# A change to a kernel

A Trainium2 kernel in raw Bass. Each change is traced through the code before it is run; then its result is given, and at the end why.

## The inputs

The reference program's inputs, by name, type and shape:

~~~text
x: float32 [32, 128, 512]
cond_1024: float32 [32, 512]
itok_BxS_2_50255: int32 [32, 128]
L0_cond_router_w: float32 [8, 512]
L0_cond_router_t_w: float32 [8, 512]
L0_cond_router_bias: float32 [8]
L0_cond_sw1: float32 [1024, 512]
L0_cond_sw3: float32 [1024, 512]
L0_cond_sw2: float32 [512, 1024]
L0_cond_rw1: float32 [8, 256, 512]
L0_cond_rw2: float32 [8, 512, 256]
L0_ffn_Wp1: float32 [512, 128]
L0_ffn_bp1: float32 [128]
L0_ffn_Wp2: float32 [128, 8]
L0_ffn_bp2: float32 [8]
L0_ffn_W1: float32 [8, 512, 1024]
L0_ffn_b1: float32 [8, 1024]
L0_ffn_W2: float32 [8, 1024, 512]
L0_ffn_b2: float32 [8, 512]
L0_ffn_Wo: float32 [512, 512]
L0_ffn_bo: float32 [512]
L1_cond_time_maa_k: float32 [512]
L1_cond_time_maa_r: float32 [512]
L1_cond_w_recept: float32 [512, 512]
L1_cond_w_key: float32 [16, 512, 1024]
L1_cond_w_value: float32 [16, 1024, 512]
L1_ffn_wf: float32 [512, 512]
L1_ffn_uf: float32 [512, 512]
L1_ffn_bf: float32 [512]
L1_ffn_wi: float32 [512, 512]
L1_ffn_ui: float32 [512, 512]
L1_ffn_bi: float32 [512]
L1_ffn_wc: float32 [512, 512]
L1_ffn_uc: float32 [512, 512]
L1_ffn_bc: float32 [512]
L1_ffn_wo: float32 [512, 512]
L1_ffn_uo: float32 [512, 512]
L1_ffn_bo: float32 [512]
L1_ffn_in_c: float32 [512]
~~~

## The kernel

This version passes the check below. Parts that the changes do not touch are left out, as marked.

~~~python
import concourse.bass as bass
from concourse import mybir
from contextlib import ExitStack
FP32 = mybir.dt.float32
FP32R = mybir.dt.float32r
BF16 = mybir.dt.bfloat16
I32 = mybir.dt.int32
U32 = mybir.dt.uint32
ALU = mybir.AluOpType
ACT = mybir.ActivationFunctionType
AX = mybir.AxisListType.X
P = 128
NB = 32
NTOK = NB * P
D = 512
DC = D // P
# ... lines 17 to 22 left out
CAP = NTOK // EH
# ... lines 24 to 39 left out
def wait_for(eng, sem, n):
    if isinstance(n, int) and n <= 0:
        return
    eng.wait_ge(sem, n)
def wait_apart(eng, sem, n):
    if isinstance(n, int) and n <= 0:
        return
    eng.wait_ge(sem, n)
    eng.nop(nofuse=True)
def software_pipeline(eng, tiles, stages, unroll=1):
    depth = max(lag for lag, _ in stages)
    head = -(-(depth + unroll) // unroll) * unroll
    def step(j, par, block=None):
        for lag, stage in stages:
            i = j - lag
            n = (par - lag) % unroll
            if not isinstance(i, int):
                stage(*((i, n, block + (par - lag - n) // unroll) if unroll > 1 else (i,)))
            elif 0 <= i < tiles:
                stage(*((i, n, i // unroll) if unroll > 1 else (i,)))
    for j in range(head):
        step(j, j % unroll)
    with eng.Fori(head // unroll, tiles // unroll) as block:
        for par in range(unroll):
            step(block * unroll + par, par, block)
    for j in range(tiles, tiles + depth):
        step(j, j % unroll)
def straight(tiles, stages):
    for j in range(tiles + max(lag for lag, _ in stages)):
        for lag, stage in stages:
            if 0 <= j - lag < tiles:
                stage(j - lag)
def product(pe, out, a, w, first, last):
    (a_hi, a_lo), (w_hi, w_lo) = a, w
    pe.matmul(out, a_hi, w_hi, start=first, stop=False, skip_group_check=True)
    pe.matmul(out, a_hi, w_lo, start=False, stop=False, skip_group_check=True)
    return pe.matmul(out, a_lo, w_hi, start=False, stop=last, skip_group_check=True)
# ... lines 77 to 90 left out
def stage_shared(nc, ins, d, keep):
# ... lines 92 to 111 left out
    with ExitStack() as ctx:
        right = lambda n, s, t=FP32: ctx.enter_context(nc.sbuf_tensor("s1_" + n, s, t, side="right"))
        sb = lambda n, s, t=FP32: ctx.enter_context(nc.sbuf_tensor("s1_" + n, s, t))
        ps = lambda n, s, t=FP32: ctx.enter_context(nc.psum_tensor("s1_" + n, s, t))
        S = sems(nc, ctx, "s1_", "const hash_const late_const ~x_in0 ~x_in1 logits_t logits_sum logits bias_ps bias "
                 "half_in00 half_in01 half_in10 half_in11 w_in0 w_in1 "
                 "w_hi w_lo ones sig dve pe_rank ~rec_out zeroed ~zero_out ~route ~tile_in0 ~tile_in1 ~tile_in2 ~tile_in3 "
                 "rw_in0 rw_in1 rw_in2 rw_in3 rw_in4 rw_hi "
                 "xt_in xt_hi xt_lo gu silu hmul h_hi h_lo mm2 o_ready ~o_out0 ~o_out1 one_hot list_ps list_sum hash_members hash_total_read hash_rank_read "
                 "rank_read members rec_done part_in0 part_in1 part_hi part_lo ~part_out0 ~part_out1")
# ... lines 122 to 139 left out
        before = sb("before", [P, P], BF16)
# ... lines 141 to 186 left out
        NG, NG0 = 3, 2
        gate_ps = [ps(f"gate{n}", [P, TG, P]) for n in range(NG)]
        up_ps = [ps(f"up{n}", [P, TG, P]) for n in range(NG)]
        first_ps = ps("first", [P, D])
# ... lines 191 to 271 left out
        def _(act):
# ... lines 273 to 279 left out
            def x_hi(g):
# ... lines 281 to 288 left out
            def split_columns(half, layer):
                act.wait_ge(S[f"half_in{half}{layer}"], 16)
                for k in range(0, DC, 2):
                    act.activation(w_hi[:, layer * DC + k:layer * DC + k + 2, half * D:(half + 1) * D],
                                   columns[half][layer][:, k:k + 2], ACT.Copy).then_inc(S["w_hi"], 1)
            def split_down(q):
                for n in range(2):
                    act.wait_ge(S[f"w_in{n}"], q * 16 + 16)
                    act.activation(d_hi[:, q * 2 + n, :], w_raw[:, n, :], ACT.Copy).then_inc(S["w_hi"], 1)
            def part_hi(v):
# ... lines 299 to 302 left out
                act.activation(part[v % 2][:, 0].bitcast(FP32R), w_raw[:, v % 2], ACT.Copy).then_inc(S["part_hi"], 1)
            def chunks(g):
                banks = NG if g else NG0
                for c in range(HC + 1):
# ... lines 307 to 317 left out
                    if c > 0:
                        act.wait_ge(S["hmul"], g * HC + c)
                        wait_for(act, S["mm2"], g * TG)
                        act.activation(ht_hi[:, c - 1], h[:, (c - 1) % 2], ACT.Copy).then_inc(S["h_hi"], 1)
# ... lines 322 to 325 left out
            def routed_hi(e):
                act.wait_ge(S["gu"], G * HC)
                act.wait_ge(S[f"rw_in{e}"], 16)
                act.activation(keep["w"][:, e, :, 0], keep["w_raw"][e][:, :, 1], ACT.Copy).then_inc(S["rw_hi"], 1)
            def o_out(g):
                for m in range(TG):
# ... lines 332 to 339 left out
                    act.activation(o_sb[:, m % 2], o_ps[m % 2][:], ACT.Copy, scale=1.0 / 3.0).then_inc(S["o_ready"], 1)
# ... lines 341 to 353 left out
        def _(dve):
# ... lines 355 to 370 left out
            def x_lo(g):
                dve.wait_ge(S["xt_hi"], g + 1)
                dve.tensor_tensor(xt_lo[:], x_raw, xt_hi[:], ALU.subtract).then_inc(S["xt_lo"], 1)
            def split_columns(half, layer):
                for k in range(0, DC, 2):
                    u, c = slice(layer * DC + k, layer * DC + k + 2), slice(half * D, (half + 1) * D)
                    dve.wait_ge(S["w_hi"], half * DC + layer * 2 + k // 2 + 1)
                    dve.tensor_tensor(w_lo[:, u, c], columns[half][layer][:, k:k + 2], w_hi[:, u, c],
                                      ALU.subtract).then_inc(S["w_lo"], 1)
            def split_down(q):
                for n in range(2):
                    u = 8 + q * 2 + n
                    dve.wait_ge(S["w_hi"], u + 1)
                    dve.tensor_tensor(d_lo[:, u - 8, :], w_raw[:, n, :], d_hi[:, u - 8, :],
                                      ALU.subtract).then_inc(S["w_lo"], 1)
# ... lines 386 to 391 left out
            def part_lo(v):
                dve.wait_ge(S["part_hi"], v + 1)
                dve.tensor_tensor(part[v % 2][:, 1].bitcast(FP32R), w_raw[:, v % 2], part[v % 2][:, 0].bitcast(FP32R),
                                  ALU.subtract).then_inc(S["part_lo"], 1)
# ... lines 396 to 450 left out
            def gates():
# ... lines 452 to 524 left out
            def hidden(g, c):
# ... lines 526 to 532 left out
                if c > 0:
                    dve.wait_ge(S["h_hi"], g * HC + c)
                    dve.tensor_tensor(ht_lo[:, c - 1], h[:, (c - 1) % 2], ht_hi[:, c - 1],
                                      ALU.subtract).then_inc(S["h_lo"], 1)
# ... lines 537 to 539 left out
            dve.wait_ge(S["const"], 16 * n_const)
# ... lines 541 to 615 left out
        def _(pe):
# ... lines 617 to 663 left out
            def down(g, lists=0):
                first = isinstance(g, int) and g == 0
# ... lines 666 to 683 left out
            pe.wait_ge(S["const"], 16 * n_const)
# ... lines 685 to 725 left out
def stage_routed(nc, ins, d, keep):
    with ExitStack() as ctx:
        sb = lambda n, s, t=FP32: ctx.enter_context(nc.sbuf_tensor("s2_" + n, s, t))
        ps = lambda n, s, t=FP32: ctx.enter_context(nc.psum_tensor("s2_" + n, s, t))
        S = sems(nc, ctx, "s2_", "w_in5 w_in6 w_in7 w_hi w_lo wo_in0 wo_in1 wo_hi wo_lo tx x_hi x_lo mm1 "
# ... lines 731 to 742 left out
        right = lambda n, s, t=FP32: ctx.enter_context(nc.sbuf_tensor("s2_" + n, s, t, side="right"))
        NI = 4
        x_hi = sb("x_hi", [P, 2, DC, P], FP32R)
        x_lo = sb("x_lo", [P, 2, DC, P], FP32R)
# ... lines 747 to 792 left out
        def _(sp):
# ... lines 794 to 798 left out
            for dst, src in ((wp1[:], ins["wp1"]), (wp2[:], ins["wp2"]), (bp1[:], ins["bp1"]),
                             (bp2[:], ins["bp2"].partition_broadcast(NB)), (number[:], ins["c_eight"]),
                             (batch_no[:], ins["c_batch"])):
                sp.dma_start(dst, src).then_inc(S["params_in"], 16)
# ... lines 803 to 805 left out
            def load(i):
                if i == WO_AT[0] + DC - 1:
                    sp.wait_ge(S["wo_lo"], DC)
                    sp.dma_start(wo_raw[:], ins["square"][1]).then_inc(S["wo_in1"], 16)
                if i == WO_AT[1] + DC - 1:
                    sp.wait_ge(S["wo_lo"], 2 * DC)
# ... lines 812 to 814 left out
                if i == CHECKED[0] - 4:
                    sp.wait_ge(S["ordered"], 1)
                    for dst, src in (("bo", "bo"), ("maa_k", "maa_k"), ("maa_r", "maa_r")):
                        sp.dma_start(keep["s4_" + dst][:], ins[src].partition_broadcast(P)).then_inc(S["s4_params_in"], 16)
# ... lines 819 to 843 left out
        def _(pool):
            for i in range(NI, RT):
# ... lines 846 to 849 left out
                if i == ER + 2 * NI + 2 + CHOICE:
                    pool.wait_ge(S["rec_in"], 16)
                    pool.wait_ge(S["wo_lo"], 2 * DC)
# ... lines 853 to 859 left out
        def _(act):
            def x_hi_(i):
                act.wait_ge(S["tx"], i + 1)
                wait_for(act, S["mm1"], i - 1)
                act.activation(x_hi[:, i % 2], tx_ps[i % 2][:], ACT.Copy).then_inc(S["x_hi"], 1)
# ... lines 865 to 868 left out
            def h_hi(i):
                act.wait_ge(S["th"], i + 1)
                wait_for(act, S["mm2"], i - 1)
                act.activation(ht_hi[:, i % 2], th_ps[i % 2], ACT.Copy).then_inc(S["h_hi"], 1)
            def o_copy(i):
                act.wait_ge(S["mm2"], i + 1)
                wait_for(act, S[f"o_out{i % NI}"], i // NI * 16)
                act.activation(o_sb[:, i % NI], o_ps[i % 2][:], ACT.Copy).then_inc(S["o_ready"], 1)
            def late_hi(i):
                n = i - LATE_AT
                if 0 <= n < len(LATE):
                    e, layer = LATE[n]
                    act.wait_ge(S[f"w_in{e}"], 16)
                    act.activation(w[:, e, layer, 0], w_raw[e][:, layer, 1], ACT.Copy).then_inc(S["w_hi"], 1)
            def wo_hi(i):
                if i in wo_piece:
# ... lines 885 to 887 left out
                    act.activation(keep["wo_hi"][:, m, k], quarter(wo_raw)[:, k], ACT.Copy).then_inc(S["wo_hi"], 1)
# ... lines 889 to 901 left out
        def _(dve):
# ... lines 903 to 910 left out
            def x_lo_(i):
                dve.wait_ge(S["x_hi"], i + 1)
                dve.tensor_tensor(x_lo[:, i % 2], tx_ps[i % 2][:], x_hi[:, i % 2], ALU.subtract).then_inc(S["x_lo"], 1)
            def h_lo(i):
                dve.wait_ge(S["h_hi"], i + 1)
                dve.tensor_tensor(ht_lo[:, i % 2], th_ps[i % 2], ht_hi[:, i % 2], ALU.subtract).then_inc(S["h_lo"], 1)
            def late_lo(i):
                n = i - LATE_AT
                if 0 <= n < len(LATE):
                    e, layer = LATE[n]
                    dve.wait_ge(S["w_hi"], n + 1)
                    dve.tensor_tensor(w[:, e, layer, 1], w_raw[e][:, layer, 1], w[:, e, layer, 0],
                                      ALU.subtract).then_inc(S["w_lo"], 1)
            def wo_lo(i):
                if i in wo_piece:
                    m, k = wo_piece[i]
                    dve.wait_ge(S["wo_hi"], DC * m + k + 1)
                    dve.tensor_tensor(keep["wo_lo"][:, m, k], quarter(wo_raw)[:, k], keep["wo_hi"][:, m, k],
                                      ALU.subtract).then_inc(S["wo_lo"], 1)
            new, rank, halves = turn_f[:, 0], turn_f[:, 1], turn_f[:, 2:4]
            run_no, later, is_last = run_f[:, 0], run_f[:, 1], run_f[:, 2]
            def combine():
                dve.wait_ge(S["params_in"], 16 * 6)
# ... lines 934 to 1014 left out
        def _(pe):
# ... lines 1016 to 1023 left out
            def turn_x(i):
                pe.wait_ge(E[f"tile_in{i % NI}"], i // NI * 16 + 16)
                wait_for(pe, S["x_lo"], i - 1)
                for k in range(DC):
                    mm = pe.transpose(tx_ps[i % 2][:, k], x[:, i % NI, k * P:(k + 1) * P], ident[:])
                mm.then_inc(S["tx"], 1)
            def up(i):
                pe.wait_ge(S["x_lo"], i + 1)
# ... lines 1032 to 1080 left out
def stage_ffn(nc, ins, d, keep):
    with ExitStack() as ctx:
        sb = lambda n, s, t=FP32: ctx.enter_context(nc.sbuf_tensor("s4_" + n, s, t))
        ps = lambda n, s, t=FP32: ctx.enter_context(nc.psum_tensor("s4_" + n, s, t))
        S = sems(nc, ctx, "s4_", "rec_in1 hrec_in0 hrec_in1 ~routed1_in ~routed2_in b1_in b2_in "
                 "w1_in0 w1_in1 w2_in00 w2_in01 w2_in10 w2_in11 "
                 "part_y y base x_plus_y ty y_hi y_lo h_ps h_add gelu th h_hi "
                 "h_lo mm2 z_add tz z_hi z_lo mmo x1 x1_out prev_in dx k_part xk r_part xr ~xk_sent txr xr_hi "
                 "xr_lo mmr r_ready ~r_out hashed_in hashed_hi")
        R = keep["routed"]
        S = S | {n: R["s4_" + n] for n in ("rec_in0", "shared_in", "x_in", "params_in", "first_w10", "first_w11", "first_w20", "first_w21")}
# ... lines 1092 to 1096 left out
        right = lambda n, s, t=FP32: ctx.enter_context(nc.sbuf_tensor("s4_" + n, s, t, side="right"))
# ... lines 1098 to 1113 left out
        right("first", [P, (CHOICE_BYTES + FIRST_BYTES) // 4])
        shared, bo, maa_k, maa_r = (keep["s4_" + n] for n in ("shared", "bo", "maa_k", "maa_r"))
# ... lines 1116 to 1127 left out
        wo_hi, wo_lo = keep["wo_hi"], keep["wo_lo"]
# ... lines 1129 to 1149 left out
        def _(sp):
# ... lines 1151 to 1168 left out
            def load_b1(i, n, turn):
                e, new = expert(sp, i), is_new(sp, i)
                wait_apart(sp, S["h_add"], 2 * i)
                sp.dma_start(b1[:], ins["b1"][e].partition_broadcast(P), cond=new).then_inc(S["b1_in"], 16)
            def load_b2(i, n, turn):
                e, new = expert(sp, i), is_new(sp, i)
                wait_apart(sp, S["z_add"], i)
                sp.dma_start(b2[:], ins["b2"][e].partition_broadcast(P), cond=new).then_inc(S["b2_in"], 16)
# ... lines 1177 to 1194 left out
            software_pipeline(sp, NB, [(0, load_rec), (2, load_b2), (1, load_b1), (3, store_x1), (2, load_hashed),
# ... lines 1196 to 1198 left out
        def _(pool):
# ... lines 1200 to 1209 left out
            def add_base(i, n, turn):
# ... lines 1211 to 1216 left out
                pool.tensor_tensor(base[:, n], base_part[:], bo[:], ALU.add).then_inc(S["base"], 1)
            def mix(i, n, turn):
                if not (isinstance(i, int) and i == NB - 1):
                    pool.wait_ge(S["prev_in"], i * 48 + 48)
                    pool.tensor_tensor(dx[:], prev[:], x1[:], ALU.subtract).then_inc(S["dx"], 1)
# ... lines 1222 to 1235 left out
            software_pipeline(pool, NB, [(0, gather), (1, add_base), (3, mix)], 2)
        @block.scalar
        def _(act):
            def load_w1(i, n, turn):
# ... lines 1240 to 1251 left out
                first = isinstance(i, int) and i == 0
                run = 0 if first else i - 1
# ... lines 1254 to 1270 left out
                def stage(i, n, turn):
                    act.wait_ge(S["h_add"], 2 * i + m + 1)
                    wait_for(act, S["th"], 2 * i + m - 1)
                    act.activation(h[:, m], h_pre[:, m], ACT.Gelu).then_inc(S["gelu"], 1)
                return stage
            def h_hi(m):
                def stage(i, n, turn):
                    act.wait_ge(S["th"], 2 * i + m + 1)
                    wait_for(act, S["mm2"], i)
                    act.activation(ht_hi[:, m * DC:(m + 1) * DC], th_ps[m][:], ACT.Copy).then_inc(S["h_hi"], 1)
                return stage
            def part_hi(dst, src, turned, used, per, name):
                def stage(i, n, turn):
                    act.wait_ge(S[turned], i + 1)
                    wait_for(act, S[used], per * i)
                    act.activation(dst[:], src[:], ACT.Copy).then_inc(S[name], 1)
                return stage
            def hashed_hi(i, n, turn):
                if isinstance(i, int) and i == NB - 1:
                    act.wait_ge(S["hashed_in"], 16)
                    for c in range(DC):
                        act.activation(keep["w1_hi"][:, c], keep["w1_raw"][:, c], ACT.Copy).then_inc(S["hashed_hi"], 1)
            def copy_r(i, n, turn):
                act.wait_ge(S["mmr"], i + 1)
                wait_for(act, S["r_out"], i * 16)
                act.activation(r[:], r_ps, ACT.Copy).then_inc(S["r_ready"], 1)
            software_pipeline(act, NB, [
# ... lines 1298 to 1301 left out
        def _(dve):
            def h_add(m):
                def stage(i, n, turn):
                    dve.wait_ge(S["h_ps"], 2 * i + m + 1)
                    if m == 0:
                        dve.wait_ge(S["b1_in"], i * 16 + 16)
                    wait_for(dve, S["gelu"], 2 * i + m - 1)
                    dve.tensor_tensor(h_pre[:, m], h_ps[m][:], b1[:, m * D:(m + 1) * D],
                                      ALU.add).then_inc(S["h_add"], 1)
                return stage
            def h_lo(m):
                def stage(i, n, turn):
                    dve.wait_ge(S["h_hi"], 2 * i + m + 1)
                    dve.tensor_tensor(ht_lo[:, m * DC:(m + 1) * DC], th_ps[m][:], ht_hi[:, m * DC:(m + 1) * DC],
                                      ALU.subtract).then_inc(S["h_lo"], 1)
                return stage
            def part_lo(dst, src, hi, hi_done, name):
                def stage(i, n, turn):
                    dve.wait_ge(S[hi_done], i + 1)
                    dve.tensor_tensor(dst[:], src[:], hi[:], ALU.subtract).then_inc(S[name], 1)
# ... lines 1322 to 1345 left out
            def last_mix(i, n, turn):
                if isinstance(i, int) and i == NB - 1:
                    dve.wait_ge(S["prev_in"], NB * 48)
                    dve.wait_ge(S["xk"], NB - 1)
                    dve.tensor_tensor(dx[:], prev[:], x1[:], ALU.subtract).then_inc(S["dx"], 1)
# ... lines 1351 to 1360 left out
            def hashed_lo(i, n, turn):
                if isinstance(i, int) and i == NB - 1:
                    for c in range(DC):
                        dve.wait_ge(S["hashed_hi"], c + 1)
                        dve.tensor_tensor(keep["w1_lo"][:, c], keep["w1_raw"][:, c], keep["w1_hi"][:, c], ALU.subtract)
            software_pipeline(dve, NB, [
# ... lines 1367 to 1371 left out
        def _(pe):
# ... lines 1373 to 1377 left out
            def up(m):
                def stage(i, n, turn):
                    if m == 0:
                        pe.wait_ge(S["y_lo"], i + 1)
                    wait_for(pe, S["h_add"], 2 * i + m - 1)
                    for k in range(DC):
                        if m == 0 and k % 2 == 0:
                            if isinstance(i, int) and i == 0:
                                pe.wait_ge(S[f"first_w1{k // 2}"], 16 * 2 * len(CHECKED))
                            else:
                                pe.wait_ge(S[f"w1_in{k // 2}"], i * 16)
                        mm = product(pe, h_ps[m][:], (y_hi[:, k], y_lo[:, k]),
                                     (weights("up", 0, k, m), weights("up", 1, k, m)), k == 0, k == DC - 1)
                    mm.then_inc(S["h_ps"], 1)
                return stage
            def turn_h(m):
                def stage(i, n, turn):
                    pe.wait_ge(S["gelu"], 2 * i + m + 1)
                    wait_for(pe, S["h_lo"], 2 * i + m - 1)
                    if m == 0:
                        wait_for(pe, S["r_ready"], min(i - 3, NB) if isinstance(i, int) else i - 3)
                    for k in range(DC):
                        mm = pe.transpose(th_ps[m][:, k], h[:, m, k * P:(k + 1) * P], ident[:])
                    mm.then_inc(S["th"], 1)
                return stage
            def turn(src, ready, dst, free, free_lag, name):
                def stage(i, n, turn):
                    pe.wait_ge(S[ready], i + 1)
                    wait_for(pe, S[free], min(i - free_lag, NB) if isinstance(i, int) else i - free_lag)
                    for k in range(DC):
                        mm = pe.transpose(dst[:, k], src[:, k * P:(k + 1) * P], ident[:])
                    mm.then_inc(S[name], 1)
                return stage
            def down(i, n, turn):
                wait_for(pe, S["z_add"], i)
                for k in range(HC):
# ... lines 1414 to 1419 left out
                    mm = product(pe, z_ps[:], (ht_hi[:, k], ht_lo[:, k]),
# ... lines 1421 to 1423 left out
            def square(out, m, parts, name):
                for k in range(DC):
                    mm = product(pe, out, (parts[0][:, k], parts[1][:, k]), (wo_hi[:, m, k], wo_lo[:, m, k]),
# ... lines 1427 to 1436 left out
            software_pipeline(pe, NB, [
# ... lines 1438 to 1440 left out
def stage_hashed(nc, ins, d, keep):
    with ExitStack() as ctx:
        sb = lambda n, s, t=FP32: ctx.enter_context(nc.sbuf_tensor("s5_" + n, s, t))
        ps = lambda n, s, t=FP32: ctx.enter_context(nc.psum_tensor("s5_" + n, s, t))
        S = sems(nc, ctx, "s5_", "x_in0 x_in1 w1_in w2_in w1_hi w1_lo w2_hi w2_lo tx0 tx1 x_hi0 x_hi1 x_lo0 x_lo1 "
                 "g_in g_hi g_lo h_ps pos relu h_hi h_lo mm2 o_ready0 o_ready1 ~o_out0 ~o_out1 "
                 "rec_in r_in c_in c_turned c_hi u_in u_hi u_lo u_again_in")
# ... lines 1448 to 1455 left out
        keep["c_hi"] = ahead("c_hi", [P, DC, P], 3 * D + 2 * UNITS * HS, FP32R)
        keep["c_lo"] = ahead("c_lo", [P, DC, P], 4 * D + 2 * UNITS * HS, FP32R)
        u, first_c, first_r, first_rec = keep["u"], keep["c"], keep["r"], keep["rec"]
        right = lambda n, s, t=FP32: ctx.enter_context(nc.sbuf_tensor("s5_" + n, s, t, side="right"))
# ... lines 1460 to 1465 left out
        x_hi = right("x_hi", [P, DC, CAP], FP32R)
# ... lines 1467 to 1469 left out
        x_lo = right("x_lo", [P, DC, CAP], FP32R)
# ... lines 1471 to 1489 left out
        def _(sp):
            def load_x(m):
                def stage(e):
                    if isinstance(e, int) and e == 0:
                        sp.wait_ge(F["xk_sent"], 16 * NB)
                    wait_for(sp, S[f"tx{m}"], e)
                    sp.dma_start(x[:, m], d["hash_in"][bass.ds(e * CAP + m * P, P)]).then_inc(S[f"x_in{m}"], 16)
                return stage
            def load_w(name, raw):
                def stage(e):
                    if name == "w1" and isinstance(e, int) and e == 0:
                        return
                    wait_for(sp, S[name + "_lo"], (e - done[name]) * DC)
                    sp.dma_start(raw[:], ins[name + "h"][e]).then_inc(S[name + "_in"], 16)
                return stage
            def store(m):
                def stage(e):
                    sp.wait_ge(S[f"o_ready{m}"], e + 1)
                    sp.dma_start(d["hash_out"][bass.ds(e * CAP + m * P, P)], o_sb[m][:]).then_inc(S[f"o_out{m}"], 16)
                return stage
            def load_ahead(e):
                if isinstance(e, int) and e == EH - 1:
# ... lines 1512 to 1516 left out
                    sp.dma_start(first_c[:], ins["in_c"].partition_broadcast(P)).then_inc(S["c_in"], 16)
# ... lines 1518 to 1526 left out
            software_pipeline(sp, EH, [(0, load_w("w1", w1_raw)), (0, load_x(0)), (0, load_x(1)), (2, store(1)),
# ... lines 1528 to 1533 left out
        def _(act):
            def split_w(name, raw, hi, used, per, c0, c1):
                def stage(e):
                    if isinstance(e, int) and e < done[name]:
                        return
                    if c0 == 0:
                        act.wait_ge(S[name + "_in"], (e - done[name]) * 16 + 16)
                        wait_for(act, S[used], e * per)
                    for c in range(c0, c1):
                        act.activation(hi[:, c], raw[:, c], ACT.Copy).then_inc(S[name + "_hi"], 1)
                return stage
            def g_hi(e):
                wait_apart(act, S["g_in"], e * 16 + 16)
                act.activation(part(keep["wx_hi"], e), g_raw[:], ACT.Copy).then_inc(S["g_hi"], 1)
            def x_hi_(m):
                def stage(e):
                    act.wait_ge(S[f"tx{m}"], e + 1)
                    wait_for(act, S["h_ps"], NQ * e)
                    act.activation(x_hi[:, :, rows(m)], tx_ps[m][:], ACT.Copy).then_inc(S[f"x_hi{m}"], 1)
                return stage
            def relu(q):
                def stage(e):
                    act.wait_ge(S["h_ps"], NQ * e + q + 1)
                    wait_for(act, S["relu"], NQ * e + q - 1)
                    act.activation(pos[:, q % 2], h_ps[q][:], ACT.Relu).then_inc(S["pos"], 1)
                return stage
            def h_hi(q):
                def stage(e):
                    act.wait_ge(S["relu"], NQ * e + q + 1)
                    wait_for(act, S["mm2"], 2 * e)
                    act.activation(quarter(ht_hi, q), quarter(h, q), ACT.Copy).then_inc(S["h_hi"], 1)
                return stage
            def out(m):
                def stage(e):
                    act.wait_ge(S["mm2"], 2 * e + m + 1)
                    wait_for(act, S[f"o_out{m}"], e * 16)
                    act.activation(o_sb[m][:], o_ps[m][:], ACT.Copy).then_inc(S[f"o_ready{m}"], 1)
                return stage
            def unit_hi(first, end):
                def stage(e):
                    if isinstance(e, int) and e == EH - 1:
                        for n in range(first, end):
                            if n < 2:
                                act.wait_ge(S["u_in"], 16)
                                act.wait_ge(S["w1_lo"], (EH - done["w1"]) * DC)
                            else:
                                act.wait_ge(S["h_ps"], EH * NQ)
                            if n >= NST:
                                act.wait_ge(S["u_again_in"], 16)
                            act.activation(u[:, n, 0], staged[:, n % NST], ACT.Copy).then_inc(S["u_hi"], 1)
                return stage
            def state_hi(e):
                if isinstance(e, int) and e == EH - 1:
                    act.wait_ge(S["c_turned"], 1)
                    act.wait_ge(S["h_ps"], EH * NQ)
                    act.activation(keep["c_hi"][:], tx_ps[0][:], ACT.Copy).then_inc(S["c_hi"], 1)
            w1 = lambda c0, c1: split_w("w1", w1_raw, w1_hi, "h_ps", NQ, c0, c1)
            w2 = lambda c0, c1: split_w("w2", w2_raw, w2_hi, "mm2", 2, c0, c1)
            software_pipeline(act, EH, [
# ... lines 1593 to 1597 left out
        def _(dve):
            def split_w(name, raw, hi, lo, c0, c1):
                def stage(e):
                    if isinstance(e, int) and e < done[name]:
                        return
                    for c in range(c0, c1):
                        dve.wait_ge(S[name + "_hi"], (e - done[name]) * DC + c + 1)
                        dve.tensor_tensor(lo[:, c], raw[:, c], hi[:, c], ALU.subtract).then_inc(S[name + "_lo"], 1)
                return stage
            def g_lo(e):
                dve.wait_ge(S["g_hi"], e + 1)
                dve.tensor_tensor(part(keep["wx_lo"], e), g_raw[:], part(keep["wx_hi"], e),
                                  ALU.subtract).then_inc(S["g_lo"], 1)
            def relu2(q):
                def stage(e):
                    dve.wait_ge(S["pos"], NQ * e + q + 1)
                    wait_for(dve, S["h_lo"], NQ * (e - 1) + q + 1)
                    dve.tensor_tensor(quarter(h, q), pos[:, q % 2], h_ps[q][:], ALU.mult).then_inc(S["relu"], 1)
                return stage
            def h_lo(q):
                def stage(e):
                    dve.wait_ge(S["h_hi"], NQ * e + q + 1)
                    dve.tensor_tensor(quarter(ht_lo, q), quarter(h, q), quarter(ht_hi, q),
                                      ALU.subtract).then_inc(S["h_lo"], 1)
                return stage
            def x_lo_(m):
                def stage(e):
                    dve.wait_ge(S[f"x_hi{m}"], e + 1)
                    dve.tensor_tensor(x_lo[:, :, rows(m)], tx_ps[m][:], x_hi[:, :, rows(m)],
                                      ALU.subtract).then_inc(S[f"x_lo{m}"], 1)
                return stage
            def unit_lo(first, end):
                def stage(e):
                    if isinstance(e, int) and e == EH - 1:
                        for n in range(first, end):
                            dve.wait_ge(S["u_hi"], n + 1)
                            dve.tensor_tensor(u[:, n, 1], staged[:, n % NST], u[:, n, 0],
                                              ALU.subtract).then_inc(S["u_lo"], 1)
                return stage
            def state_lo(e):
                if isinstance(e, int) and e == EH - 1:
                    dve.wait_ge(S["c_hi"], 1)
                    dve.tensor_tensor(keep["c_lo"][:], tx_ps[0][:], keep["c_hi"][:], ALU.subtract)
            w1 = lambda c0, c1: split_w("w1", w1_raw, w1_hi, w1_lo, c0, c1)
            w2 = lambda c0, c1: split_w("w2", w2_raw, w2_hi, w2_lo, c0, c1)
            software_pipeline(dve, EH, [
# ... lines 1644 to 1648 left out
        def _(pe):
            def turn_x(m):
                def stage(e):
                    pe.wait_ge(S[f"x_in{m}"], e * 16 + 16)
                    wait_for(pe, S[f"x_lo{m}"], e)
                    for k in range(DC):
                        mm = pe.transpose(tx_ps[m][:, k], x[:, m, k * P:(k + 1) * P], ident[:])
                    mm.then_inc(S[f"tx{m}"], 1)
                return stage
            def up(q):
                def stage(e):
                    if q == 0:
                        for m in range(2):
                            pe.wait_ge(S[f"x_lo{m}"], e + 1)
                        wait_for(pe, S["w1_lo"], (e + 1 - done["w1"]) * DC)
                    wait_for(pe, S["relu"], NQ * (e - 1) + q + 1)
                    for c in range(2):
                        chunk = slice((2 * q + c) * P, (2 * q + c + 1) * P)
                        for k in range(DC):
                            mm = product(pe, h_ps[q][:, c], (w1_hi[:, k, chunk], w1_lo[:, k, chunk]),
                                         (x_hi[:, k], x_lo[:, k]), k == 0, k == DC - 1)
                    mm.then_inc(S["h_ps"], 1)
                return stage
            def down(m):
                def stage(e):
                    wait_for(pe, S[f"o_ready{m}"], e)
                    for k in range(HC):
                        if k % 2 == 0:
                            pe.wait_ge(S["w2_lo"], e * DC + k // 2 + 1)
                            pe.wait_ge(S["h_lo"], NQ * e + k // 2 + 1)
                        mm = product(pe, o_ps[m][:], (ht_hi[:, k, rows(m)], ht_lo[:, k, rows(m)]),
                                     (w2_chunk(w2_hi, k), w2_chunk(w2_lo, k)), k == 0, k == HC - 1)
                    mm.then_inc(S["mm2"], 1)
# ... lines 1682 to 1686 left out
                    for k in range(DC):
                        mm = pe.transpose(tx_ps[0][:, k], first_c[:, k * P:(k + 1) * P], ident[:])
                    mm.then_inc(S["c_turned"], 1)
            software_pipeline(pe, EH, [
                (1, up(0)), (1, up(1)), (1, up(2)), (1, up(3)), (1, turn_state), (0, turn_x(0)), (0, turn_x(1)), (1, down(0)),
                (1, down(1))])
def stage_recurrent(nc, ins, d, keep, out):
    with ExitStack() as ctx:
# ... lines 1695 to 1701 stand in the diff
        NG = 3
        G_G, G_I, G_F = range(NG)
        ident = keep["ident"]
        wx_hi, wx_lo = keep["wx_hi"], keep["wx_lo"]
        u = keep["u"]
        state_w = lambda part, g, k: u[:, 2 * g + k // 2, part, (k % 2) * D:(k % 2 + 1) * D]
        raw = sb("raw", [P, 2, HS])
        uo = raw[:].rearrange("p u (k n) -> p (u k) n", n=D)
        wo_hi, wo_lo = wx_hi[:, 0], wx_lo[:, 0]
        x2t = sb("x2t", [P, NB, DC, P])
        bias = sb("bias", [P, NG, D])
        bo = sb("bo", [P, D])
        gate = sb("gate", [P, NG, D])
        c, c_hi, c_lo = keep["c"], keep["c_hi"], keep["c_lo"]
        x_hi = sb("x_hi", [P, 2, DC, P], FP32R)
        x_lo = sb("x_lo", [P, 2, DC, P], FP32R)
        rec, r = keep["rec"], keep["r"]
        y = sb("y", [P, D])
        x2 = sb("x2", [P, D])
        ct = x2
        g_ps = [[ps(f"g{n}_{g}", [P, D]) for g in range(NG)] for n in range(2)]
# ... lines 1723 to 1731 stand in the diff
            def load(i):
# ... lines 1733 to 1743 stand in the diff
            def load_x1(i, n, turn):
                wait_for(sp, S["p_out"], i - NO + 1)
                sp.dma_start(c_x1[n], d["x1"][i]).then_inc(S[f"x1_in{n}"], 16)
            def store(i, n, turn):
                sp.wait_ge(S["p_out"], i + 1)
                sp.dma_start(out[i], p_out[n]).then_inc(S[f"out{n}"], 16)
            sp.wait_ge(S["c"], NB)
            software_pipeline(sp, NB, [(0, load_x1), (3, store)], NO)
            for n in range(NO):
                sp.wait_ge(S[f"out{n}"], 16 * NB // NO)
        @block.gpsimd
        def _(pool):
            def fetch(i):
                wait_for(pool, S["rec_in"], i * 16)
                wait_apart(pool, S["x2"], i)
                pool.indirect_dma_start(y[:], None, d["hash_out"],
                                        bass.IndirectOffsetOnAxis(rec[:, SLOTH:SLOTH + 1].bitcast(U32), 0)
                                        ).then_inc(S["y_in"], 16)
                pool.wait_ge(S["y_in"], i * 16 + 16)
                pool.wait_ge(S["r_sig"], i + 1)
                wait_for(pool, S["tx"], i)
                pool.tensor_tensor(x2[:], y[:], r[:], ALU.mult).then_inc(S["x2"], 1)
            for m in range(2):
                pool.wait_ge(H[f"o_out{m}"], 16 * EH)
            fetch(0)
            with pool.Fori(1, NB) as i:
                fetch(i)
        @block.scalar
        def _(act):
# ... lines 1773 to 1790 stand in the diff
            def before_output(i, n, turn):
                if isinstance(i, int) and i == NB - 1:
                    act.wait_ge(S["wo_in"], 16)
                    act.wait_ge(S["xpart"], NB * NG)
                    act.activation(wo_hi.rearrange("p k n -> p (k n)"), raw[:].rearrange("p u n -> p (u n)"),
                                   ACT.Copy).then_inc(S["wo_hi"], 1)
                    act.wait_ge(S["x_raw"], NB)
                    for t in range(2):
                        p_hi(t, t, 0, early=True)
            def c_part(s):
                if isinstance(s, int) and s == NB:
                    return
                act.wait_ge(S["tc"], s)
# ... lines 1804 to 1824 stand in the diff
                    else:
                        dve.wait_ge(S["gates"], (i - 1) * NG + g + 1)
                    wait_for(dve, S["c"], i)
                    dve.tensor_tensor(gate[:, g], g_ps[n][g][:], bias[:, g], ALU.add).then_inc(S["added"], 1)
                dve.wait_ge(S["acted"], i * NG + 2)
                dve.tensor_tensor(gate[:, G_I], gate[:, G_I], gate[:, G_G], ALU.mult).then_inc(S["ig"], 1)
                dve.wait_ge(S["acted"], i * NG + 3)
                dve.tensor_tensor(gate[:, G_F], gate[:, G_F], c[:], ALU.mult).then_inc(S["fc"], 1)
                dve.wait_ge(S["ig"], i + 1)
                dve.wait_ge(S["fc"], i + 1)
# ... lines 1835 to 1845 stand in the diff
                    dve.tensor_tensor(wo_lo.rearrange("p k n -> p (k n)"), raw[:].rearrange("p u n -> p (u n)"),
                                      wo_hi.rearrange("p k n -> p (k n)"), ALU.subtract).then_inc(S["wo_lo"], 1)
                    for t in range(2):
                        p_lo(t, t, 0, early=True)
            def c_part(s):
                if isinstance(s, int) and s == NB:
                    return
# ... lines 1853 to 1871 stand in the diff
                pe.wait_ge(S["x2"], i + 1)
                wait_for(pe, S["x_raw"], i)
                for k in range(DC):
                    mm = pe.transpose(tx_ps[:, k], x2[:, k * P:(k + 1) * P], ident[:])
                mm.then_inc(S["tx"], 1)
            def x_part(gs):
                def stage(i, n, turn):
                    pe.wait_ge(S["x_lo"], i + 1)
                    for g in gs:
# ... lines 1881 to 1894 stand in the diff
                if isinstance(i, int) and i == 0:
                    return
                pe.wait_ge(S["c_lo"], i)
                for g in range(NG):
                    for k in range(DC):
                        mm = product(pe, g_ps[n][g][:], (c_hi[:, k], c_lo[:, k]),
                                     (state_w(0, g, k), state_w(1, g, k)), False, k == DC - 1)
                    mm.then_inc(S["gates"], 1)
            def turn_c(s):
                pe.wait_ge(S["c"], s)
                wait_for(pe, S["c_lo"], s - 1)
                for k in range(DC):
# ... lines 1907 to 1918 stand in the diff
                if isinstance(i, int) and i == NB - 1:
                    pe.wait_ge(S["wo_lo"], 1)
# ... lines 1921 to 1938 stand in the diff
    "r_bias": ([ER], FP32), "rw": ([ER, P, DC * HR + RC * D], FP32), "sw": ([12, P, HS], FP32),
    "wp1": ([P, DC, P], FP32), "wp2": ([P, ER], FP32), "bp1": ([P, 1], FP32), "bp2": ([ER], FP32),
    "w1": ([ER, P, DC, HS], FP32), "w2": ([ER, P, DC, HS], FP32), "b1": ([ER, HS], FP32), "b2": ([ER, D], FP32),
    "square": ([2, P, DC * D], FP32), "bo": ([D], FP32), "maa_k": ([D], FP32),
    "maa_r": ([D], FP32), "cond": ([NB, D], FP32), "w1h": ([EH, P, DC, HS], FP32),
    "w2h": ([EH, P, DC, HS], FP32), "gate_x": ([EH, P, 3 * DC * D // EH], FP32), "gate_w": ([8, P, HS], FP32), "gate_bias": ([3, D], FP32),
    "uo": ([P, 2 * HS], FP32), "bo_r": ([D], FP32), "in_c": ([D], FP32),
    "c_batch": ([NB, 1], FP32), "c_eight": ([NB, ER], FP32),
# ... lines 1947 to 1965 left out
def lay_out(x, cond_1024, itok_BxS_2_50255, L0_cond_router_w, L0_cond_router_t_w, L0_cond_router_bias, L0_cond_sw1,
# ... lines 1967 to 1989 left out
    a.update(wp1=chunked(L0_ffn_Wp1), wp2=L0_ffn_Wp2, bp1=L0_ffn_bp1[:, None], bp2=L0_ffn_bp2,
             w1=by_expert(L0_ffn_W1), w2=by_expert(L0_ffn_W2), b1=L0_ffn_b1, b2=L0_ffn_b2,
             square=np.stack([square(L0_ffn_Wo), square(L1_cond_w_recept.T)]), bo=L0_ffn_bo, maa_k=L1_cond_time_maa_k,
# ... lines 1993 to 1995 left out
    a.update(w1h=by_expert(L1_cond_w_key), w2h=by_expert(L1_cond_w_value),
# ... lines 1997 to 1999 left out
             bo_r=L1_ffn_bo, in_c=L1_ffn_in_c)
    a.update(constants())
    return a
def build(nc, ins, out):
    with ExitStack() as ctx:
# ... lines 2005 to 2013 left out
        with ExitStack() as two:
            for n in ("wo_hi", "wo_lo"):
# ... lines 2016 to 2031 left out
    ins = {n: nc.dram_tensor("in_" + n, shape, dtype, kind="ExternalInput").ap() for n, (shape, dtype) in SHAPES.items()}
# ... lines 2033 to 2035 left out
~~~

## The check

Each version is built for the chip and then run in the instruction-level simulator with its race detector on. The run must end, and the outputs must be finite and agree with the reference within bounds. A version can fail by a data race, a semaphore race, a deadlock, NaN or inf, wrong values, a read of memory that it has not written, or a refusal by the build. The simulator fills memory that was never written with NaN and refuses most reads of bytes that still belong to an earlier tile.

## Change 1, to the kernel above

~~~diff
--- before.py
+++ after.py
@@ -1695,7 +1695,7 @@
         sb = lambda n, s, t=FP32: ctx.enter_context(nc.sbuf_tensor("s6_" + n, s, t))
         ps = lambda n, s, t=FP32: ctx.enter_context(nc.psum_tensor("s6_" + n, s, t))
         S = sems(nc, ctx, "s6_", "params_in wo_in wo_hi wo_lo rec_in ~y_in r_in r_sig x2 tx x_raw x_hi x_lo xpart "
-                 "gates added acted ig fc c tc c_hi c_lo uo_in ct_ready const_ps const "
+                 "gates added acted ig fc c tc c_hi c_lo late_in uo_in ct_ready const_ps const "
                  "p_hi p_lo p_ps p_add p_tanh x1_in0 x1_in1 x1_in2 x1_in3 p_out out0 out1 out2 out3")
         H = keep["hashed"]
         ctx.enter_context(nc.sbuf_tensor("s6_loaded_ahead", [P, STATE_BYTES // 4], FP32, side="right"))
@@ -1723,9 +1723,11 @@
         tx_ps = ps("tx_ps", [P, DC, P])
         tc_ps = ps("tc_ps", [P, DC, P])
         NO = 4
+        EARLY_P = 3
         c_x1 = [bias[:, 0], bias[:, 1], bias[:, 2], gate[:, 0]]
         p_out = [r[:], y[:], gate[:, 1], c[:]]
         p_sum = [x2[:], gate[:, 2]]
+        p_ps = [g_ps[n % 2][n // 2][:] for n in range(NO)]
         block = ctx.enter_context(nc.Block(no_gpsimd_drain=True))
         @block.sync
         def _(sp):
@@ -1733,11 +1735,14 @@
                 wait_for(sp, S["x2"], i)
                 sp.dma_start(rec[:], d["rec"][i]).then_inc(S["rec_in"], 16)
                 sp.dma_start(r[:], d["r"][i]).then_inc(S["r_in"], 16)
+            sp.wait_ge(S["y_in"], 16)
             for g in range(NG):
                 sp.dma_start(bias[:, g], ins["gate_bias"][g].partition_broadcast(P)).then_inc(S["params_in"], 16)
-            sp.dma_start(bo[:], ins["bo_r"].partition_broadcast(P)).then_inc(S["params_in"], 16)
+            load(1)
+            load(2)
+            sp.dma_start(bo[:], ins["bo_r"].partition_broadcast(P)).then_inc(S["late_in"], 16)
             sp.dma_start(raw[:], ins["gate_w"][UNITS:UNITS + 2].rearrange("u p n -> p u n")).then_inc(S["wo_in"], 16)
-            with sp.Fori(1, NB) as i:
+            with sp.Fori(3, NB) as i:
                 load(i)
             sp.wait_ge(S["wo_lo"], 1)
             sp.dma_start(raw[:].rearrange("p u n -> p (u n)"), ins["uo"]).then_inc(S["uo_in"], 16)
@@ -1773,18 +1778,18 @@
             def r_sigmoid(i):
                 wait_for(act, S["r_in"], i * 16)
                 act.activation(r[:], r[:], ACT.Sigmoid).then_inc(S["r_sig"], 1)
-            def x_parts(i):
+            def x_parts(i, n, turn):
                 act.wait_ge(S["tx"], i + 1)
                 act.activation(x2t[:, i], tx_ps[:], ACT.Copy).then_inc(S["x_raw"], 1)
                 act.wait_ge(S["x_raw"], i + 1)
-                wait_apart(act, S["xpart"], i * NG)
-                act.activation(x_hi[:, 0], x2t[:, i], ACT.Copy).then_inc(S["x_hi"], 1)
+                wait_apart(act, S["xpart"], (i - 1) * NG)
+                act.activation(x_hi[:, n], x2t[:, i], ACT.Copy).then_inc(S["x_hi"], 1)
             def gates(i, n, turn):
                 for g, f in ((G_G, ACT.Tanh), (G_I, ACT.Sigmoid), (G_F, ACT.Sigmoid)):
                     act.wait_ge(S["added"], i * NG + g + 1)
                     act.activation(gate[:, g], gate[:, g], f).then_inc(S["acted"], 1)
             def p_hi(i, n, turn, early=False):
-                if isinstance(i, int) and i < 2 and not early:
+                if isinstance(i, int) and i < EARLY_P and not early:
                     return
                 wait_apart(act, S["p_ps"], i - 1)
                 act.activation(x_hi[:, n], x2t[:, i], ACT.Copy).then_inc(S["p_hi"], 1)
@@ -1804,21 +1809,22 @@
                 act.activation(c_hi[:], tc_ps[:], ACT.Copy).then_inc(S["c_hi"], 1)
             software_pipeline(act, NB, [
                 (0, lambda i, n, turn: r_sigmoid(i)), (2, before_output), (2, gates),
-                (2, lambda i, n, turn: c_part(i + 1)), (0, lambda i, n, turn: x_parts(i))], 2)
+                (2, lambda i, n, turn: c_part(i + 1)), (0, x_parts)], 2)
+            p_hi(2, 0, 1, early=True)
             act.wait_ge(S["tc"], NB)
             act.activation(ct[:], tc_ps[:].rearrange("p k n -> p (k n)"), ACT.Copy).then_inc(S["ct_ready"], 1)
             def p_tanh(i, n, turn):
                 act.wait_ge(S["p_add"], i + 1)
                 act.activation(p_sum[n], p_sum[n], ACT.Tanh).then_inc(S["p_tanh"], 1)
-            software_pipeline(act, NB, [(0, p_hi), (1, p_tanh)], 2)
+            software_pipeline(act, NB, [(0, p_hi), (2, p_tanh)], 2)
         @block.vector
         def _(dve):
             def x_lo_(i, n, turn):
                 dve.wait_ge(S["x_hi"], i + 1)
-                dve.tensor_tensor(x_lo[:, 0], x2t[:, i], x_hi[:, 0], ALU.subtract).then_inc(S["x_lo"], 1)
+                dve.tensor_tensor(x_lo[:, n], x2t[:, i], x_hi[:, n], ALU.subtract).then_inc(S["x_lo"], 1)
             def gates(i, n, turn):
                 if isinstance(i, int) and i == 0:
-                    dve.wait_ge(S["params_in"], 64)
+                    dve.wait_ge(S["params_in"], 48)
                 for g in (G_G, G_I, G_F):
                     if isinstance(i, int) and i == 0:
                         dve.wait_ge(S["xpart"], g + 1)
@@ -1835,11 +1841,14 @@
                 wait_for(dve, S["tc"], i)
                 dve.tensor_tensor(c[:], gate[:, G_F], gate[:, G_I], ALU.add).then_inc(S["c"], 1)
             def p_lo(i, n, turn, early=False):
-                if isinstance(i, int) and i < 2 and not early:
+                if isinstance(i, int) and i < EARLY_P and not early:
                     return
                 n = n % 2
                 dve.wait_ge(S["p_hi"], i + 1)
                 dve.tensor_tensor(x_lo[:, n], x2t[:, i], x_hi[:, n], ALU.subtract).then_inc(S["p_lo"], 1)
+            def p_lo_rest(i, n, turn):
+                if not isinstance(i, int) or i > EARLY_P:
+                    p_lo(i, n, turn)
             def before_output(i, n, turn):
                 if isinstance(i, int) and i == NB - 1:
                     dve.wait_ge(S["wo_hi"], 1)
@@ -1853,19 +1862,22 @@
                 dve.wait_ge(S["c_hi"], s)
                 dve.tensor_tensor(c_lo[:], tc_ps[:], c_hi[:], ALU.subtract).then_inc(S["c_lo"], 1)
             software_pipeline(dve, NB, [(2, before_output), (2, gates), (2, lambda i, n, turn: c_part(i + 1)), (0, x_lo_)], 2)
+            p_lo(2, 2, 0, early=True)
+            p_lo(3, 3, 0)
+            dve.wait_ge(S["late_in"], 16)
             dve.wait_ge(S["const_ps"], 1)
             dve.tensor_tensor(bo[:], g_ps[0][2][:], bo[:], ALU.add).then_inc(S["const"], 1)
             dve.wait_ge(S["const"], 1)
             def p_add(i, n, turn):
                 dve.wait_ge(S["p_ps"], i + 1)
                 wait_for(dve, S["p_out"], i - 1)
-                dve.tensor_tensor(p_sum[n % 2], g_ps[n % 2][0][:], bo[:], ALU.add).then_inc(S["p_add"], 1)
+                dve.tensor_tensor(p_sum[n % 2], p_ps[n], bo[:], ALU.add).then_inc(S["p_add"], 1)
             def p_out_(i, n, turn):
                 dve.wait_ge(S["p_tanh"], i + 1)
                 dve.wait_ge(S[f"x1_in{n}"], turn * 16 + 16)
                 wait_for(dve, S[f"out{n}"], turn * 16)
                 dve.tensor_tensor(p_out[n], p_sum[n % 2], c_x1[n], ALU.add).then_inc(S["p_out"], 1)
-            software_pipeline(dve, NB, [(0, p_lo), (1, p_add), (2, p_out_)], NO)
+            software_pipeline(dve, NB, [(2, p_add), (0, p_lo_rest), (3, p_out_)], NO)
         @block.tensor
         def _(pe):
             def turn_x(i, n, turn):
@@ -1881,14 +1893,14 @@
                         wait_for(pe, S["added"], (i - 2) * NG + g + 1)
                         for k in range(DC):
                             at_zero = isinstance(i, int) and i == 0
-                            mm = product(pe, g_ps[n][g][:], (x_hi[:, 0, k], x_lo[:, 0, k]),
+                            mm = product(pe, g_ps[n][g][:], (x_hi[:, n, k], x_lo[:, n, k]),
                                          (wx_hi[:, g, k], wx_lo[:, g, k]), k == 0 and not at_zero,
                                          k == DC - 1 and at_zero)
                         mm.then_inc(S["xpart"], 1)
                 return stage
-            def first_c_part():
-                for g in range(NG):
-                    for k in range(DC):
+            def first_c_part(parts):
+                for g, ks in parts:
+                    for k in ks:
                         product(pe, g_ps[0][g][:], (c_hi[:, k], c_lo[:, k]), (state_w(0, g, k), state_w(1, g, k)),
                                 k == 0, False)
             def c_part(i, n, turn):
@@ -1907,12 +1919,14 @@
                     mm = pe.transpose(tc_ps[:, k], c[:, k * P:(k + 1) * P], ident[:])
                 mm.then_inc(S["tc"], 1)
             def p(i, n, turn, early=False):
-                if isinstance(i, int) and i < 2 and not early:
+                if isinstance(i, int) and i < EARLY_P and not early:
                     return
                 pe.wait_ge(S["p_lo"], i + 1)
-                wait_for(pe, S["p_add"], i - 1)
+                wait_for(pe, S["p_add"], i - NO + 1)
+                if isinstance(i, int) and i == NO - 1:
+                    pe.wait_ge(S["added"], (NB - 1) * NG + G_I + 1)
                 for k in range(DC):
-                    mm = product(pe, g_ps[n][0][:], (x_hi[:, n, k], x_lo[:, n, k]), (wo_hi[:, k], wo_lo[:, k]),
+                    mm = product(pe, p_ps[n], (x_hi[:, n % 2, k], x_lo[:, n % 2, k]), (wo_hi[:, k], wo_lo[:, k]),
                                  k == 0, k == DC - 1)
                 mm.then_inc(S["p_ps"], 1)
             def first_outputs(i, n, turn):
@@ -1921,18 +1935,26 @@
                     pe.wait_ge(S["added"], i * NG + 1)
                     for t in range(2):
                         p(t, t, 0, early=True)
-            first_c_part()
+            def turn_first(first):
+                def stage(i, n, turn):
+                    if first == (isinstance(i, int) and i == 1) and not (isinstance(i, int) and i == 0):
+                        turn_x(i, n, turn)
+                return stage
+            first_c_part([(G_G, range(DC)), (G_I, range(DC)), (G_F, range(DC // 2))])
+            turn_x(0, 0, 0)
+            first_c_part([(G_F, range(DC // 2, DC))])
             software_pipeline(pe, NB, [
                 (2, c_part), (1, x_part((0, 1))), (2, first_outputs), (2, lambda i, n, turn: turn_c(i + 1)),
-                (1, x_part((2,))),
-                (0, turn_x)], 2)
+                (0, turn_first(True)), (1, x_part((2,))),
+                (0, turn_first(False))], 2)
+            p(2, 2, 0, early=True)
             pe.wait_ge(S["ct_ready"], 1)
             pe.wait_ge(S["uo_in"], 16)
             for k in range(DC):
                 mm = pe.matmul(g_ps[0][2][:], ct[:, k * P:(k + 1) * P], uo[:, k],
                                start=(k == 0), stop=(k == DC - 1))
             mm.then_inc(S["const_ps"], 1)
-            software_pipeline(pe, NB, [(1, p)], 2)
+            software_pipeline(pe, NB, [(1, p)], NO)
 SHAPES = {
     "x_rows": ([NTOK, D], FP32), "xt_groups": ([8, P, NB // 8, DC, P], FP32),
     "ids": ([P, NB], I32), "cond_t": ([P, DC, NB], FP32), "rt_w": ([P, DC, ER], FP32), "r_w": ([P, DC, ER], FP32),
~~~

### Trace

1. The hunks, in order.
 - Semaphore list of `stage_recurrent`: `late_in` added.
 - Constants: `EARLY_P = 3`; `p_ps = [g_ps[n % 2][n // 2][:] for n in range(NO)]`, four banks: g_ps[0][0], g_ps[1][0], g_ps[0][1], g_ps[1][1].
 - SP: waits `y_in` 16 before the bias loads; `load(1)` and `load(2)` pulled out of the Fori; `bo` counts on `late_in`.
 - ACT: `x_parts` uses `x_hi[:, n]` and waits `xpart` at (i-1)*NG; `p_hi` skips i < 3; `p_hi(2, 0, 1, early=True)` added; `p_tanh` moves to lag 2.
 - DVE: `x_lo[:, n]`; `params_in` 48; `p_lo_rest`; `p_lo(2, 2, 0, early=True)` and `p_lo(3, 3, 0)` before the last pipeline; `p_add` lag 2, `p_out_` lag 3.
 - PE: x part reads parity n; `first_c_part(parts)` split around `turn_x(0, 0, 0)`; `turn_first`; `p` over four banks; `p(2, 2, 0, early=True)`; last pipeline unrolled by NO.

2. SP loads. Does `load(2)`, now ahead of `bo` and `raw`, close a cycle? It waits `x2` >= 2. Pool's `fetch(1)` needs `rec_in` 16 (from `load(1)`), `r_sig` 2 and `tx` 1. `r_sig` 2 is `r_sigmoid(1)` on ACT, after `x_parts(0)`, which needs `tx` 1 from PE's `turn_x(0, 0, 0)`. That needs `x2` 1, from `fetch(0)`, whose rec and r were loaded ahead. None of these reads `bo` or `raw`. The Fori then covers 3 to 31, so each row is loaded once. `y_in` 16 comes from `fetch(0)`. No cycle here.

3. Counts. `params_in` now gets three bias loads, 48, and DVE waits 48. `bo` gives `late_in` 16, waited before the add into `bo`. The `raw` load still signals `wo_in`, waited at 16 in `before_output`. These agree.

4. Two-slot x_hi/x_lo. Is slot n rewritten while still being read? `x_parts(2)` writes slot 0 after `xpart` >= 3, which is `x_part(0)` complete for three gates; `x_part(0)` itself waited `x_lo` 1, so DVE's read is over too. For i = 17 the wait is 48, the count at the end of `x_part(15)`. For i = 31 it is 90, the end of `x_part(29)`. For i = 0 and 1 the arguments are -3 and 0 and `wait_for`-style returns apply, with fresh slots. DVE writes `x_lo[:, n]` only after that `x_hi` increment. The slot reuse is ordered.

5. PE head. `turn_first(True)` runs `turn_x` only for i = 1; `turn_first(False)` skips 0 and 1 and takes 2 onwards and every symbolic i. With the explicit `turn_x(0, 0, 0)` each i runs once. The G_F group starts with k == 0 before the transpose and continues after it; the transpose writes `tx_ps`, a separate [P, DC, P] fp32 tensor, 2 KiB, so its own bank. By the Trainium skill's PSUM page a first matmul clears written bits only in the bank it targets, so the open G_F group survives.

6. Early outputs and banks. ACT's `before_output` at i = 31 waits `xpart` 96, then runs `p_hi(0)` and `p_hi(1)`: `p_hi` = 2. PE `p(0)` and `p(1)` use g_ps[0][0] and g_ps[1][0], behind `added` >= 94, the read of g_ps[1][0] by the last gates. `p(2)` uses g_ps[0][1], last read by gates(30), complete before `c_part(31)`. `p(3)` uses g_ps[1][1], with a wait `added` >= 31*3+1+1 = 95. Later reuse waits `p_add` >= i-3, the add of i-4. g_ps[0][2] stays for the constant. Banks are protected.

7. After the ACT state pipeline: `p_hi(2, 0, 1, early=True)` waits `p_ps` 1, met by `p(0)`, and raises `p_hi` to 3. Then `ct` is copied, and `software_pipeline(act, NB, [(0, p_hi), (2, p_tanh)], 2)` begins. Depth 2 and unroll 2 give head 4, so j = 0..3 are plain integers:
 - j = 0 and 1: `p_hi` returns for i < 3; `p_tanh` has a negative i.
 - j = 2: `p_hi(2)` returns; `p_tanh(0)` executes `act.wait_ge(S["p_add"], i + 1)`, that is `p_add` >= 1.
 - j = 3: only here does `p_hi(3)` run, raising `p_hi` to 4.

8. DVE over the same interval. After its state pipeline: `p_lo(2, 2, 0, early=True)` waits `p_hi` 3 and passes. Then `p_lo(3, 3, 0)`: does the early return take it? The test is `i < EARLY_P`, 3 < 3, false, so the body runs: `dve.wait_ge(S["p_hi"], i + 1)`, which is `p_hi` >= 4. Only below this come the `late_in` wait, the constant add and `software_pipeline(dve, NB, [(2, p_add), ...`, whose j = 2 holds `p_add(0)`, the first increment of `p_add`.

9. Can either wait be met otherwise? `p_hi` is incremented only in `p_hi`: twice in `before_output`, once early, next at ACT j = 3. `p_add` is incremented only in `p_add`, all inside DVE's last pipeline. ACT and DVE queues are strict FIFO according to the Trainium skill's PSUM page, so ACT cannot issue `p_hi(3)` past the blocked `p_tanh(0)`, nor DVE `p_add(0)` past the blocked `p_lo(3)`. ACT waits `p_add` >= 1 held behind DVE's `p_hi` >= 4; DVE waits `p_hi` >= 4 held behind ACT. The cycle is closed with `p_hi` = 3 and `p_add` = 0.

10. Other engines. PE passes `p(2)` (`p_lo` 3), then the constant matmul, and halts in `p(3)` on `p_lo` 4. SP's `store(0)` waits `p_out` 1 for ever. Neither feeds the two stuck waits.

11. Weighing. The slot, bank and count changes close on printed waits. The ACT/DVE cycle is fixed by program order and holds on every schedule, reached after the recurrent loop. The forecast is a deadlock at `p_tanh(0)` against `p_lo(3)`.

Verdict before the run: it deadlocks (chance of passing: 3 in 100).

### Result

The version deadlocked.

~~~text
DeadlockException: Deadlock detected!
simulate(): machine quiescent with 7 timeline(s) still parked — deadlock:
  Core 0: ACT waits for DVE, DVE waits for ACT.
  The program has branches, so an instruction said to be still to come may never run.
  Core 0: ACT is stuck at I-21939 (Activation, kernel.py:1818): s6_p_add (Sem189) is 0 and must be >= 1. DVE I-22175 (TensorTensor, kernel.py:1874) would add 1, but comes 4 instructions after I-22169, where DVE is stuck; 11 more instructions would add to it.
  Core 0: DVE is stuck at I-22169 (TensorTensor, kernel.py:1848): s6_p_hi (Sem192) is 3 and must be >= 4. ACT I-21942 (Activation, kernel.py:1795) would add 1, but comes 2 instructions after I-21939, where ACT is stuck; 2 more instructions would add to it.
  Core 0: PL is stuck at I-23106 (EventSemaphore): barrier_Pool_Activation_PE_DVE_SP_gather (Sem96) is 0 and must be >= 4. ACT I-23098 (EventSemaphore, just after kernel.py:1818) would add 1, but comes 21 instructions after I-21939, where ACT is stuck; 3 more instructions would add to it.
  Core 0: PE is stuck at I-22941 (EventSemaphore, just before kernel.py:74): s6_p_lo (Sem191) is 3 and must be >= 4. DVE I-22169 (TensorTensor, kernel.py:1848) would add 1, but DVE is stuck at it; 8 more instructions would add to it.
  Core 0: SP is stuck at I-21660 (DMACopy, kernel.py:1754): s6_p_out (Sem183) is 0 and must be >= 1. DVE I-22180 (TensorTensor, kernel.py:1879) would add 1, but comes 7 instructions after I-22169, where DVE is stuck; 11 more instructions would add to it.
~~~

## Trying a fix

Steps 7 to 9 found it: ACT is parked in `p_tanh(0)` with `s6_p_add` at 0, DVE in `p_lo(3, 3, 0)` with `s6_p_hi` at 3. `p_hi(3)` must precede `p_tanh(0)`; a lag of 3 supplies that and keeps the early `p_lo(3)`.

~~~diff
--- before.py
+++ after.py
@@ -1817,5 +1817,5 @@
                 act.wait_ge(S["p_add"], i + 1)
                 act.activation(p_sum[n], p_sum[n], ACT.Tanh).then_inc(S["p_tanh"], 1)
-            software_pipeline(act, NB, [(0, p_hi), (2, p_tanh)], 2)
+            software_pipeline(act, NB, [(0, p_hi), (3, p_tanh)], 2)
         @block.vector
         def _(dve):
~~~

At j = 3 ACT now runs `p_hi(3)`, whose wait for `p_ps` 2 is met by `p(0)` and `p(1)`, before `p_tanh(0)`. DVE passes `p_lo(3)` and reaches `p_add(0)`. In later steps `p_add(j - 2)` needs `p_out(j - 4)`, hence `p_tanh(j - 4)`, which precedes `p_hi(j)`, so no cycle returns. The head becomes 6 and the slot parity follows the lag. The risk is a race in the output phase that the deadlock hid; the printed waits speak against one. Chance of passing: 90 in 100.

The patched version passed the check.

The run confirms that with lag 3 all the waits can pass and no race shows in the output phase; the patched version was not run on a chip. The patch cures the fault. It gives up the lag of 2: `p_tanh(i)` now queues behind `p_hi(i + 3)`, so behind `p(i + 1)`. Dropping `p_lo(3, 3, 0)` and testing `i >= EARLY_P` in `p_lo_rest` should be another mend by the printed waits; it was not run. No other hunk was tested alone.

## Why change 1 failed

Deciding rule: a wait cannot pass if an increment that it still needs can come only from behind it, directly or through another engine's queue. It follows from the code, with strict FIFO for ScalarE and VectorE from the Trainium skill's PSUM page. Before the change both engines hoisted two pieces and ran `p_tanh` and `p_add` at lag 1: DVE issued `p_add(0)` at its step 1, before `p_lo(2)`, so `p_tanh(0)` could pass and ACT could go on to `p_hi(2)`. A chip would hang likewise (not run).

The trace in hindsight. The forecast was right, and steps 7 to 9 decided it. Step 10's PE and SP stops appear in the message as well. The recounted waits hold: 48 and 90 in step 4, 94 and 95 in step 6, head 4 in step 7.

Step 2's statement that `fetch(0)` has its rec and r "loaded ahead" rests partly on left-out lines of `load_ahead`; the run got past it, since ACT and DVE both reached the output phase. The trace named no second fault, and the patched version showed none.

To carry over. When pieces are hoisted ahead of a software pipeline or a stage's lag changes, compare on each engine how many pieces are hoisted, and list what the first steps run in order: a consumer hoisted one piece further than its producer can block the very signal that the producer's queue waits for first.
